# Shared-expert hidden blocks redistributed between GpSimd and VectorE, with the routing-count matmul moved in the TensorE order

A Trainium2 kernel in raw Bass, reviewed for correctness before it was run.

## The reference

~~~python
import numpy as np
import jax
import jax.numpy as jnp
def _softmax(x, axis=-1):
    return jax.nn.softmax(x, axis=axis)
def _gelu(x):
    return jax.nn.gelu(x, approximate=True)
def _silu(x):
    return jax.nn.silu(x)
def _sigmoid(x):
    return jax.nn.sigmoid(x)
def _layernorm(x, axis=-1, eps=1e-05):
    m = jnp.mean(x, axis=axis, keepdims=True)
    v = jnp.var(x, axis=axis, keepdims=True)
    return (x - m) / jnp.sqrt(v + eps)
def _scatter_add(tgt, idx, src, axis=0):
    return tgt.at[idx].add(src)
def _segment_sum(src, seg, n):
    return jax.ops.segment_sum(src, seg, n)
kernel_name = 'mk_seq_postln_d1_jaxref_r4_9d5e8f'
def setup_inputs(seed: int=0):
    np.random.seed(seed)
    _w = jnp.asarray
    def _L0_attn_setup():
        import jax, jax.numpy as jnp
        import numpy as np
        B, S, HID = (1, 1024, 512)
        NH, D = (16, 128)
        RATIO, TOPK, WIN = (4, 8, 128)
        ROPE_DIM = D // 2
        EPS = 1e-06
        NEG = -1e+30
        def rmsnorm(x, w):
            return x * jax.lax.rsqrt(jnp.mean(x * x, axis=-1, keepdims=True) + EPS) * w
        def apply_rope(x, pos):
            half = ROPE_DIM // 2
            inv = 1.0 / 10000.0 ** (jnp.arange(half, dtype=x.dtype) * (2.0 / ROPE_DIM))
            ang = pos.astype(x.dtype)[:, None] * inv[None, :]
            cos, sin = (jnp.cos(ang), jnp.sin(ang))
            x1, x2, rest = (x[..., :half], x[..., half:ROPE_DIM], x[..., ROPE_DIM:])
            return jnp.concatenate([x1 * cos - x2 * sin, x1 * sin + x2 * cos, rest], axis=-1)
        key = jax.random.key(seed)
        ks = jax.random.split(key, 16)
        n = jax.random.normal
        s = 0.02
        return {'hidden_states': n(ks[0], (B, S, HID), jnp.float32), 'Wq': n(ks[1], (HID, NH * D)) * s, 'bq': jnp.zeros((NH * D,)), 'Wcmp': n(ks[2], (HID, 1)) * s, 'bcmp': jnp.zeros((1,)), 'Wk': n(ks[3], (HID, D)) * s, 'bk': jnp.zeros((D,)), 'Wv': n(ks[4], (HID, D)) * s, 'bv': jnp.zeros((D,)), 'Wlk': n(ks[5], (HID, NH * D)) * s, 'blk': jnp.zeros((NH * D,)), 'Wlv': n(ks[6], (HID, NH * D)) * s, 'blv': jnp.zeros((NH * D,)), 'qn_w': jnp.ones((D,)), 'kn_w': jnp.ones((D,)), 'Wo': n(ks[7], (NH * D, HID)) * s, 'bo': jnp.zeros((HID,))}
    _L0_attn_in = _L0_attn_setup()
    def _L0_ffn_setup():
        import jax, jax.numpy as jnp
        import numpy as np
        DIM = 512
        INTER = 352
        E = 16
        TOPK = 4
        G = 4
        TOPK_G = 2
        N_SHARED = 2
        ROUTE_SCALE = 1.0
        INIT_STD = 0.02
        B, S = (1, 512)
        key = jax.random.key(seed)
        ks = jax.random.split(key, 9)
        std = INIT_STD
        x = jax.random.normal(ks[0], (B, S, DIM), jnp.float32)
        gate_w = jax.random.normal(ks[1], (E, DIM), jnp.float32) * std
        expert_bias = jnp.zeros((E,), jnp.float32)
        w1 = jax.random.normal(ks[2], (E, DIM, INTER), jnp.float32) * std
        w3 = jax.random.normal(ks[3], (E, DIM, INTER), jnp.float32) * std
        w2 = jax.random.normal(ks[4], (E, INTER, DIM), jnp.float32) * std
        sh = N_SHARED * INTER
        sw1 = jax.random.normal(ks[5], (DIM, sh), jnp.float32) * std
        sw3 = jax.random.normal(ks[6], (DIM, sh), jnp.float32) * std
        sw2 = jax.random.normal(ks[7], (sh, DIM), jnp.float32) * std
        return {'x': x, 'gate_w': gate_w, 'expert_bias': expert_bias, 'w1': w1, 'w2': w2, 'w3': w3, 'sw1': sw1, 'sw2': sw2, 'sw3': sw3}
    _L0_ffn_in = _L0_ffn_setup()
    _d = {'L0_attn_hidden_states': _L0_attn_in['hidden_states'], 'L0_attn_Wq': _L0_attn_in['Wq'], 'L0_attn_bq': _L0_attn_in['bq'], 'L0_attn_Wcmp': _L0_attn_in['Wcmp'], 'L0_attn_bcmp': _L0_attn_in['bcmp'], 'L0_attn_Wk': _L0_attn_in['Wk'], 'L0_attn_bk': _L0_attn_in['bk'], 'L0_attn_Wv': _L0_attn_in['Wv'], 'L0_attn_bv': _L0_attn_in['bv'], 'L0_attn_Wlk': _L0_attn_in['Wlk'], 'L0_attn_blk': _L0_attn_in['blk'], 'L0_attn_Wlv': _L0_attn_in['Wlv'], 'L0_attn_blv': _L0_attn_in['blv'], 'L0_attn_qn_w': _L0_attn_in['qn_w'], 'L0_attn_kn_w': _L0_attn_in['kn_w'], 'L0_attn_Wo': _L0_attn_in['Wo'], 'L0_attn_bo': _L0_attn_in['bo'], 'L0_ffn_gate_w': _L0_ffn_in['gate_w'], 'L0_ffn_expert_bias': _L0_ffn_in['expert_bias'], 'L0_ffn_w1': _L0_ffn_in['w1'], 'L0_ffn_w2': _L0_ffn_in['w2'], 'L0_ffn_w3': _L0_ffn_in['w3'], 'L0_ffn_sw1': _L0_ffn_in['sw1'], 'L0_ffn_sw2': _L0_ffn_in['sw2'], 'L0_ffn_sw3': _L0_ffn_in['sw3']}
    _x0 = _d['L0_attn_hidden_states']
    _d['L0_attn_hidden_states'] = jax.random.normal(jax.random.fold_in(jax.random.key(seed), 1), (1, 2048, 512), dtype=_x0.dtype)
    del _x0
    return _d
def reference(L0_attn_hidden_states, L0_attn_Wq, L0_attn_bq, L0_attn_Wcmp, L0_attn_bcmp, L0_attn_Wk, L0_attn_bk, L0_attn_Wv, L0_attn_bv, L0_attn_Wlk, L0_attn_blk, L0_attn_Wlv, L0_attn_blv, L0_attn_qn_w, L0_attn_kn_w, L0_attn_Wo, L0_attn_bo, L0_ffn_gate_w, L0_ffn_expert_bias, L0_ffn_w1, L0_ffn_w2, L0_ffn_w3, L0_ffn_sw1, L0_ffn_sw2, L0_ffn_sw3):
    def _L0_attn_ref(hidden_states, Wq, bq, Wcmp, bcmp, Wk, bk, Wv, bv, Wlk, blk, Wlv, blv, qn_w, kn_w, Wo, bo):
        import jax, jax.numpy as jnp
        import numpy as np
        B, S, HID = (1, 1024, 512)
        NH, D = (16, 128)
        RATIO, TOPK, WIN = (4, 8, 128)
        ROPE_DIM = D // 2
        EPS = 1e-06
        NEG = -1e+30
        def rmsnorm(x, w):
            return x * jax.lax.rsqrt(jnp.mean(x * x, axis=-1, keepdims=True) + EPS) * w
        def apply_rope(x, pos):
            half = ROPE_DIM // 2
            inv = 1.0 / 10000.0 ** (jnp.arange(half, dtype=x.dtype) * (2.0 / ROPE_DIM))
            ang = pos.astype(x.dtype)[:, None] * inv[None, :]
            cos, sin = (jnp.cos(ang), jnp.sin(ang))
            x1, x2, rest = (x[..., :half], x[..., half:ROPE_DIM], x[..., ROPE_DIM:])
            return jnp.concatenate([x1 * cos - x2 * sin, x1 * sin + x2 * cos, rest], axis=-1)
        Bq, Sq, _ = hidden_states.shape
        C = Sq // RATIO
        scale = 1.0 / jnp.sqrt(jnp.float32(D))
        pos = jnp.arange(Sq)
        q = (hidden_states @ Wq + bq).reshape(Bq, Sq, NH, D).transpose(0, 2, 1, 3)
        q = apply_rope(rmsnorm(q, qn_w), pos)
        w_log = (hidden_states @ Wcmp + bcmp).reshape(Bq, C, RATIO)
        w_cmp = jax.nn.softmax(w_log, axis=-1)
        entries = jnp.einsum('bcr,bcrh->bch', w_cmp, hidden_states.reshape(Bq, C, RATIO, HID))
        block_ends = jnp.arange(1, C + 1) * RATIO - 1
        ck = apply_rope(rmsnorm(entries @ Wk + bk, kn_w), block_ends)
        cv = entries @ Wv + bv
        sc = jnp.einsum('bhsd,bcd->bhsc', q, ck) * scale
        causal = block_ends[None, None, None, :] <= pos[None, None, :, None]
        sc = jnp.where(causal, sc, NEG)
        tv, ti = jax.lax.top_k(sc, TOPK)
        sel = (tv > NEG / 2).astype(sc.dtype)
        m = jnp.max(tv, axis=-1, keepdims=True)
        e = jnp.exp(tv - m) * sel
        pw = e / jnp.maximum(e.sum(axis=-1, keepdims=True), 1e-09)
        v_g = cv[jnp.arange(Bq)[:, None, None, None], ti]
        ctx_sparse = jnp.einsum('bhsk,bhskd->bhsd', pw, v_g)
        lk = apply_rope(rmsnorm((hidden_states @ Wlk + blk).reshape(Bq, Sq, NH, D).transpose(0, 2, 1, 3), kn_w), pos)
        lv = (hidden_states @ Wlv + blv).reshape(Bq, Sq, NH, D).transpose(0, 2, 1, 3)
        nc = Sq // WIN
        qc = q.reshape(Bq, NH, nc, WIN, D)
        def windowize(x):
            prev = jnp.pad(x, ((0, 0), (0, 0), (WIN, 0), (0, 0)))[:, :, :-WIN].reshape(Bq, NH, nc, WIN, D)
            cur = x.reshape(Bq, NH, nc, WIN, D)
            return jnp.concatenate([prev, cur], axis=3)
        kw, vw = (windowize(lk), windowize(lv))
        i = jnp.arange(WIN)[:, None]
        j = jnp.arange(2 * WIN)[None, :]
        rel = i + WIN - j
        band = (rel >= 0) & (rel <= WIN)
        kpos_ok = jnp.arange(nc)[:, None, None] * WIN - WIN + j[None] >= 0
        mask = band[None] & kpos_ok
        sl = jnp.einsum('bhcqd,bhckd->bhcqk', qc, kw) * scale
        sl = jnp.where(mask[None, None], sl, NEG)
        pl = jax.nn.softmax(sl, axis=-1)
        ctx_local = jnp.einsum('bhcqk,bhckd->bhcqd', pl, vw).reshape(Bq, NH, Sq, D)
        merged = (ctx_sparse + ctx_local) * 0.5
        out = merged.transpose(0, 2, 1, 3).reshape(Bq, Sq, NH * D) @ Wo + bo
        return out
    def _L0_ffn_ref(x, gate_w, expert_bias, w1, w2, w3, sw1, sw2, sw3):
        import jax, jax.numpy as jnp
        import numpy as np
        DIM = 512
        INTER = 352
        E = 16
        TOPK = 4
        G = 4
        TOPK_G = 2
        N_SHARED = 2
        ROUTE_SCALE = 1.0
        INIT_STD = 0.02
        B, S = (1, 512)
        b, s, d = x.shape
        T = b * s
        xf = x.reshape(T, d)
        scores = jax.nn.sigmoid(xf @ gate_w.T)
        original_scores = scores
        scores = scores + expert_bias
        sg = scores.reshape(T, G, E // G)
        group_scores = sg.max(axis=-1)
        _, gidx = jax.lax.top_k(group_scores, TOPK_G)
        gmask = jnp.zeros((T, G), bool).at[jnp.arange(T)[:, None], gidx].set(True)
        masked = jnp.where(gmask[:, :, None], sg, -jnp.inf).reshape(T, E)
        _, idx = jax.lax.top_k(masked, TOPK)
        w = jnp.take_along_axis(original_scores, idx, axis=1)
        w = w / jnp.sum(w, axis=-1, keepdims=True)
        w = w * ROUTE_SCALE
        cw = jnp.zeros((T, E), x.dtype).at[jnp.arange(T)[:, None], idx].add(w)
        h = jax.nn.silu(jnp.einsum('td,edh->teh', xf, w1)) * jnp.einsum('td,edh->teh', xf, w3)
        y = jnp.einsum('teh,ehd,te->td', h, w2, cw)
        z = jax.nn.silu(xf @ sw1) * (xf @ sw3) @ sw2
        return (y + z).reshape(b, s, d)
    x = L0_attn_hidden_states
    x = _layernorm(x + _L0_attn_ref(x, L0_attn_Wq, L0_attn_bq, L0_attn_Wcmp, L0_attn_bcmp, L0_attn_Wk, L0_attn_bk, L0_attn_Wv, L0_attn_bv, L0_attn_Wlk, L0_attn_blk, L0_attn_Wlv, L0_attn_blv, L0_attn_qn_w, L0_attn_kn_w, L0_attn_Wo, L0_attn_bo), axis=-1)
    x = _layernorm(x + _L0_ffn_ref(x, L0_ffn_gate_w, L0_ffn_expert_bias, L0_ffn_w1, L0_ffn_w2, L0_ffn_w3, L0_ffn_sw1, L0_ffn_sw2, L0_ffn_sw3), axis=-1)
    return x
_drawn_inputs = setup_inputs
def setup_inputs(seed=0):
    import zlib
    import numpy as np
    out = dict(_drawn_inputs(seed))
    spreads = {'L0_attn_bq': (0.0, 0.372),
     'L0_attn_bk': (0.0, 0.375),
     'L0_attn_bv': (0.0, 0.1),
     'L0_attn_blk': (0.0, 0.8),
     'L0_attn_blv': (0.0, 0.1),
     'L0_attn_qn_w': (1.0, 0.6),
     'L0_attn_kn_w': (1.0, 0.6),
     'L0_attn_bo': (0.0, 0.1),
     'L0_ffn_expert_bias': (0.0, 0.416)}
    factors = {'L0_ffn_gate_w': 3.775, 'L0_ffn_w1': 2.803, 'L0_ffn_w2': 2.745, 'L0_ffn_w3': 2.745}
    for name, (base, spread) in spreads.items():
        noise = np.random.default_rng([zlib.crc32(name.encode()), seed]).standard_normal(out[name].shape)
        drawn = base * np.exp(spread * noise) if base else spread * noise
        out[name] = jnp.asarray(drawn.astype(out[name].dtype))
    for name, factor in factors.items():
        out[name] = (out[name] * factor).astype(out[name].dtype)
    return out
~~~

## The kernel before

This version passed the check below.

Parts that the change does not touch are left out, as marked.

~~~python
from contextlib import ExitStack
import numpy as np
import concourse.bass as bass
from concourse import mybir
F32 = mybir.dt.float32
F32R = mybir.dt.float32r
BF16 = mybir.dt.bfloat16
I32 = mybir.dt.int32
U32 = mybir.dt.uint32
ALU = mybir.AluOpType
ACT = mybir.ActivationFunctionType
AX = mybir.AxisListType
P = 128
S = 2048
HID = 512
KC = HID // P
NH = 16
D = 128
NT = S // P
RATIO = 4
C = S // RATIO
CB = C // P
EPT = P // RATIO
TOPK = 8
ROT = D // 4
CH = 512
NCH = S // CH
TPC = CH // P
EPS = 1e-6
LN_EPS = 1e-5
NEG = -1e30
FLOOR = -1e29
TAKEN = 3e38
INTER = 352
HB = 3
E = 16
NSH = 2
EG = 4
G = E // EG
PICK = 4
PICK_G = 2
MAXT = PICK * NT + E + 2
EARLY = NCH - 1
RING = 3
WCOLS = 2 * KC * INTER + HB * HID
HEAD_COLS = 3 * KC * D + 2 + D
def hb_rows(b):
    return min(P, INTER - b * P)
def wait_for(eng, sem, count):
    if isinstance(count, int) and count <= 0:
        return
    eng.wait_ge(sem, count)
def build(nc, t):
    ctx = ExitStack()
    with ctx:
        def sb(name, shape, dt=F32, stack=ctx):
            return stack.enter_context(nc.sbuf_tensor(name, shape, dt))
        def sem(name, stack=ctx):
            return stack.enter_context(nc.semaphore(name))
        bank = [ctx.enter_context(nc.psum_tensor(f"bank{i}", [P, CH], F32)) for i in range(8)]
        acc = sb("acc", [P, NT, HID])
        ident = sb("ident", [P, P])
        xs = nc.dram_tensor("slots_in", [MAXT * P, HID], F32, kind="Internal").ap()
        ys = nc.dram_tensor("slots_out", [MAXT * P, HID], F32, kind="Internal").ap()
# ... lines 65 to 73 left out
def attention(nc, t, bank, xT, acc, ident, slots_dram, zero_sem, zero_count, sb, sem, sb_for):
# ... lines 75 to 88 left out
    with s1:
        compress(nc, t, bank, xT, acc, ident, ones, half, band, diag, identb, cosk, cosq, sin,
                 norm_w, ckT, cv, wh, w_in, lambda n, s, d=F32: sb_for(n, s, d, s1),
                 lambda n: s1.enter_context(nc.semaphore(n)))
    heads(nc, t, bank, xT, acc, ident, slots_dram, zero_sem, zero_count, ones, half, band, diag, identb, cosk, cosq, sin,
          ckT, cv, wh, w_in, sb, sem)
def compress(nc, t, bank, xT, acc, ident, ones, half, band, diag, identb, cosk, cosq, sin,
# ... lines 96 to 116 left out
    POOL_TILES = 3
# ... lines 118 to 126 left out
    with nc.Block() as block:
# ... lines 128 to 216 left out
        def _(dve):
# ... lines 218 to 232 left out
            dve.wait_ge(wstep, 3)
            dve.tensor_tensor(w4, w4, gmax[:, :].unsqueeze(2).to_broadcast([NT, EPT, RATIO]), ALU.subtract).then_inc(wstep, 1)
            dve.wait_ge(wexp, 1)
            dve.tensor_reduce(gsum[:, :], w4, AX.X, ALU.add).then_inc(wstep, 1)
# ... lines 237 to 277 left out
def heads(nc, t, bank, xT, acc, ident, slots_dram, zero_sem, zero_count, ones, half, band, diag, identb, cosk, cosq, sin,
# ... lines 279 to 305 left out
    SSQ = 2 * P
# ... lines 307 to 381 left out
    def pe_scores(pe, n, h, par, tile):
# ... lines 383 to 389 left out
        pe.matmul(b_local[:, local_cols(tile)], q, kT[par][:, max(tile - 1, 0) * P:(tile + 1) * P],
                  start=True, stop=True).then_inc(s_scores, 1)
    def pe_turn(pe, n, tile):
        pe.wait_ge(s_prob, n + 1)
# ... lines 394 to 410 left out
    def pe_out(pe, i, n, tile):
# ... lines 412 to 418 left out
        three_products(pe, b_out[:, :], (odd_hi[:, tile % 2, :], odd_lo[:, tile % 2, :]),
                       (wo_hi[:, 1, :], wo_lo[:, 1, :]), False, True).then_inc(s_out, 1)
    def pe_pair(pe, i, first=False, last=False):
        for j in range(2 * NT):
            n, par, tile = i * 32 + j, j // NT, j % NT
# ... lines 424 to 447 left out
    def dve_unit(dve, h, par, u):
# ... lines 449 to 464 left out
        else:
# ... lines 466 to 472 left out
            keys = kT[par][:, tiles.start * P:tiles.stop * P]
            dve.tensor_tensor(keys, keys, src[:, 2 * P:4 * P], ALU.mult).then_inc(s_uvec, 1)
    def dve_nfac(dve, h, par):
        dve.wait_ge(s_rstd, h * 2 + 2)
        dve.tensor_scalar(nfac[par][:, :], qfac[par][:, :], -1.0, None, ALU.mult).then_inc(s_nfac, 1)
    def dve_ctx(dve, n, par, tile):
        dve.wait_ge(s_ctxc, n + 1)
        dve.tensor_tensor(ctx_half(even_lo, odd_lo, par, tile), b_ctx[:, 0:P],
                          ctx_half(even_hi, odd_hi, par, tile).bitcast(F32), ALU.subtract).then_inc(s_ctxl, 1)
    def dve_wo(dve, i):
        dve.wait_ge(s_woh, i + 1)
        dve.tensor_tensor(wo_lo[:, :, :], wo[:, :, :], wo_hi[:, :, :].bitcast(F32), ALU.subtract).then_inc(s_wol, 1)
    def dve_step(dve, i, n, par, tile, ms_of, ctx_of):
        b, w, lc = tile % 2, width(tile), local_cols(tile)
# ... lines 487 to 511 left out
    def dve_acc(dve, i, tile):
        dve.wait_ge(s_out, i * 16 + (tile + 1))
        dve.tensor_tensor(acc[:, tile, :], acc[:, tile, :], b_out[:, :], ALU.add).then_inc(s_acc, 1)
    def dve_pair(dve, i, first=False, last=False):
        for j in range(2 * NT):
            n, par, tile = i * 32 + j, j // NT, j % NT
# ... lines 518 to 532 left out
    def act_square(act, h, par, u):
        act.wait_ge(s_unit, h * 16 + (u + 1))
        act.activation(square[u % 2][:, :], b_unit[u % 2][:, :], ACT.Square,
                       bias=bias_col(par, 1 if u < 4 else 0)).then_inc(s_square, 1)
    def act_probT(act, n, tile):
        act.wait_ge(s_turn, n + 1)
# ... lines 539 to 554 left out
    def act_wo(act, i):
        act.wait_ge(wo_in, i * 16 + 16)
        wait_for(act, s_out, i * 16)
        act.copy(wo_hi[:, :, :], wo[:, :, :]).then_inc(s_woh, 1)
    def act_pair(act, i, first=False, last=False):
        for j in range(2 * NT):
            n, par, tile = i * 32 + j, j // NT, j % NT
# ... lines 562 to 575 left out
    def pool_rstd(pool, h, par, which):
        pool.wait_ge(s_ms, h * 2 + (which + 1))
        src, dst = (kms, krstd) if which == 0 else (qms, qfac)
        pool.tensor_tensor(dst[par][:, :], src[:, :], half[:, 0:NT], ALU.pow).then_inc(s_rstd, 1)
    def pool_prob(pool, n, tile):
        b, w = tile % 2, width(tile)
# ... lines 582 to 584 left out
        pool.tensor_scalar(prob[b][:, 0:w], prob[b][:, 0:w], share[b][:, 0:1], 1.0, ALU.mult,
                           ALU.mult).then_inc(s_prob, 1)
    def pool_pair(pool, i, first=False, last=False):
        for j in range(2 * NT):
            n, par, tile = i * 32 + j, j // NT, j % NT
# ... lines 590 to 596 left out
    NP = NH // 2
    with nc.Block() as block:
        @block.sync
        def _(sp):
            def load_head(h, par):
                wait_for(sp, s_uvec, h * 16 - 16)
                sp.dma_start(wh[par][:, :], t["wh"][h, :, :] if isinstance(h, int)
                             else t["wh"][bass.ds(h, 1), :, :].rearrange("o p c -> (o p) c")).then_inc(w_in[par], 16)
            def load_wo(i):
                wait_for(sp, s_wol, i)
                rows = t["Wo"][0:2 * D, :] if isinstance(i, int) and i == 0 else t["Wo"][bass.ds(i * (2 * D), 2 * D), :]
                sp.dma_start(wo[:, :, :], rows.rearrange("(a d) n -> d a n", a=2)).then_inc(wo_in, 16)
            sp.wait_ge(s_zero, 1)
# ... lines 610 to 622 left out
        def _(pe):
# ... lines 624 to 629 left out
            pe.wait_ge(s_ms, 2)
            pe_pair(pe, 0, first=True)
            with pe.Fori(1, NP - 1) as i:
                pe_pair(pe, i)
            pe_pair(pe, NP - 1, last=True)
            n = NH * NT
            pe_turn(pe, n - 1, NT - 1)
# ... lines 637 to 640 left out
        def _(dve):
# ... lines 642 to 645 left out
            dve_nfac(dve, 0, 0)
            dve_pair(dve, 0, first=True)
            with dve.Fori(1, NP - 1) as i:
                dve_pair(dve, i)
            dve_pair(dve, NP - 1, last=True)
            dve_ctx(dve, NH * NT - 2, 1, NT - 2)
            dve_acc(dve, NP - 1, NT - 2)
# ... lines 653 to 655 left out
        def _(act):
            for u in range(8):
                act_square(act, 0, 0, u)
            act_pair(act, 0, first=True)
            with act.Fori(1, NP - 1) as i:
                act_pair(act, i)
            act_pair(act, NP - 1, last=True)
            n = NH * NT
            act_probT(act, n - 1, NT - 1)
            act_ctx(act, n - 1, 1, NT - 1)
        @block.gpsimd
        def _(pool):
# ... lines 668 to 672 left out
            pool_rstd(pool, 0, 0, 1)
            pool_pair(pool, 0, first=True)
            with pool.Fori(1, NP - 1) as i:
                pool_pair(pool, i)
            pool_pair(pool, NP - 1, last=True)
def feed_forward(nc, t, bank, acc, ident, xs, ys, zeroed, sb_in, sem_in):
    whole = ExitStack()
# ... lines 680 to 704 left out
def first_norm_and_split(nc, t, acc, mv, rstd, neghalf, stats, whi, wlo, sb, sem):
    st = ExitStack()
    with st:
        PARTS = 4
        NP = NSH * PARTS
# ... lines 710 to 716 left out
        with nc.Block() as block:
# ... lines 718 to 733 left out
            def _(dve):
# ... lines 735 to 743 left out
                for i in range(NP):
                    dve.wait_ge(s_hi, i + 1)
                    dve.tensor_tensor(wlo[:, i // PARTS, cols(i)], staged[:, i, :],
                                      whi[:, i // PARTS, cols(i)].bitcast(F32), ALU.subtract)
def three_products(pe, out, hi_lo_w, hi_lo_x, first, last):
    (wh_, wl_), (xh_, xl_) = hi_lo_w, hi_lo_x
    pe.matmul(out, wl_, xh_, start=first, stop=False)
    pe.matmul(out, wh_, xl_, start=False, stop=False)
    return pe.matmul(out, wh_, xh_, start=False, stop=last)
# ... lines 753 to 758 left out
def route_and_shared(nc, t, bank, acc, ident, xs, zeroed, mv, rstd, slots, pick_w, tile_expert, first_tile,
                     whi, wlo, sb, sem):
    DVE_FROM = 2
    assert EARLY == DVE_FROM + 1
    AT_ONCE = 3
    st = ExitStack()
    with st:
        raw = [sb(f"raw{i}", [P, CH], F32, st) for i in range(3)]
        up3 = [sb(f"up3_{i}", [P, CH], F32, st) for i in range(2)]
        shared = sb("shared", [P, DVE_FROM * TPC, HID], F32, st)
        gateT = sb("gateT", [P, KC, E], F32, st)
        ebias = sb("ebias", [P, E], F32, st)
# ... lines 771 to 776 left out
        picked = sb("picked", [P, NT, E], F32, st)
        pickedb = sb("pickedb", [P, NT, E], BF16, st)
        trib = sb("trib", [P, 2, P], BF16, st)
        tri = sb("tri", [P, 2, P], F32, st)
        before = [sb(f"before{i}", [P, NT, E], F32, st) for i in range(2)]
        slotf = sb("slotf", [P, NT, E], F32, st)
        load = sb("load", [P, E], F32, st)
        ramp = sb("ramp", [P, MAXT], F32, st)
        tiles = [sb(f"tiles{i}", [P, E], F32, st) for i in range(2)]
        by16 = sb("by16", [P, E, E], F32, st)
        byt = sb("byt", [P, MAXT, E], F32, st)
        texp = sb("texp", [P, MAXT], F32, st)
        slot4 = sb("slot4", [P, NT, PICK], F32, st)
        csum = sb("csum", [P, NT], F32, st)
        xhi = [sb(f"xhi{i}", [P, KC, CH], F32R, st) for i in range(1)]
        xlo = [sb(f"xlo{i}", [P, KC, CH], F32R, st) for i in range(1)]
        gate = [sb(f"gate{i}", [P, CH], F32, st) for i in range(2)]
        hid = [sb(f"hid{i}", [P, CH], F32, st) for i in range(2)]
        hhi = sb("hhi", [P, NSH * HB, CH], F32R, st)
        hlo = sb("hlo", [P, NSH * HB, CH], F32R, st)
        g_in, s_turned, s_raw, s_logits, s_sig, s_r, s_pick, s_count, s_slots, s_scat = (sem(x, st) for x in (
            "gate_in", "x1_turned", "x1_raw", "gate_done", "sig_done", "router_step", "picked_done",
            "counts_done", "slots_done", "scatter_done"))
        s_xt, s_xhi, s_xlo, s_up, s_silu, s_hid, s_hhi, s_hlo, s_y = (sem(x, st) for x in (
            "sh_xt", "sh_xhi", "sh_xlo", "sh_up", "sh_silu", "sh_hid", "sh_hhi", "sh_hlo", "sh_y"))
        s_norm, s_yc = sem("ln1_done", st), sem("sh_y_copied", st)
        NB = NSH * HB
        gate_bank = (bank[0], bank[1], bank[6])
        def gate_group(q):
            return range(max(q, 0) * AT_ONCE, min((q + 1) * AT_ONCE, NT))
        def y_bank(m):
            return bank[6 + m % 2] if m < DVE_FROM * TPC else (bank[6], bank[7], bank[0], bank[1])[m % TPC]
        def low_of_x(eng, c, k):
            eng.wait_ge(s_xhi, c * KC + k + 1)
            src = bank[k % 2] if c >= DVE_FROM else raw[k % 2]
            eng.tensor_tensor(xlo[0][:, k, :], src[:, :], xhi[0][:, k, :].bitcast(F32), ALU.subtract).then_inc(s_xlo, 1)
        def hidden(eng, n, q):
            rows = hb_rows(q % HB)
            eng.wait_ge(s_silu, n + 1)
            src = bank[4 + q % 2] if n >= DVE_FROM * NB else up3[n % 2]
            eng.tensor_tensor(hid[n % 2][0:rows, :], gate[n % 2][0:rows, :], src[0:rows, :], ALU.mult).then_inc(s_hid, 1)
        def low_of_hidden(eng, n, q):
            rows = hb_rows(q % HB)
            eng.wait_ge(s_hhi, n + 1)
            eng.tensor_tensor(hlo[0:rows, q, :], hid[n % 2][0:rows, :], hhi[0:rows, q, :].bitcast(F32),
                              ALU.subtract).then_inc(s_hlo, 1)
        def chunk_halves(eng, c):
            for k in range(KC):
                low_of_x(eng, c, k)
            for q in range(NB):
                n = c * NB + q
                hidden(eng, n, q)
                low_of_hidden(eng, n, q)
        with nc.Block() as block:
            @block.sync
            def _(sp):
                sp.dma_start(gateT[:, :, :], t["gateT"].rearrange("(k p) e -> p k e", p=P)).then_inc(g_in, 16)
                sp.dma_start(ebias[:, :], t["ebias"].broadcast_to([P, E])).then_inc(g_in, 16)
                sp.dma_start(tri[:, :, :], t["tri"]).then_inc(g_in, 16)
                sp.dma_start(ramp[:, :], t["ramp"].broadcast_to([P, MAXT])).then_inc(g_in, 16)
            @block.tensor
            def _(pe):
                def gate_logits(n):
                    pe.wait_ge(s_raw, n + 1)
                    for k in range(KC):
                        mm = pe.matmul(bank[7][:, n * E:(n + 1) * E], raw[n % 3][:, k * P:(k + 1) * P], gateT[:, k, :],
                                       start=(k == 0), stop=(k == KC - 1))
                    return mm
                def gate_turn(n):
                    pe.wait_ge(s_norm, n + 1)
                    wait_for(pe, s_raw, n - 2)
                    for k in range(KC):
                        mm = pe.transpose(gate_bank[n % 3][:, k * P:(k + 1) * P], acc[:, n, k * P:(k + 1) * P], ident[:, :])
                    mm.then_inc(s_turned, 1)
                def turn(c, k):
                    if c < DVE_FROM:
                        wait_for(pe, s_xhi, c * KC + k)
                    else:
                        pe.wait_ge(s_xlo, c * KC + k - 1)
                    b = k % 2 if c >= DVE_FROM else 0
                    pe.wait_ge(s_norm, (c + 1) * TPC)
                    for i in range(TPC):
                        mm = pe.transpose(bank[b][:, i * P:(i + 1) * P], acc[:, c * TPC + i, k * P:(k + 1) * P],
                                          ident[:, :])
                    mm.then_inc(s_xt, 1)
                def up(c, q):
                    n = c * NB + q
                    s, b = divmod(q, HB)
                    rows = hb_rows(b)
                    if q == 0:
                        pe.wait_ge(s_xlo, (c + 1) * KC)
                    wait_for(pe, s_hid, n - 1)
                    for w in range(2):
                        for k in range(KC):
                            at = w13_cols(w, k)[0] + b * P
                            mm = three_products(pe, bank[2 + 2 * w + q % 2][0:rows, :],
                                                (whi[:, s, at:at + rows], wlo[:, s, at:at + rows]),
                                                (xhi[0][:, k, :], xlo[0][:, k, :]), k == 0, k == KC - 1)
                    mm.then_inc(s_up, 1)
                def down(c):
                    pe.wait_ge(s_hlo, (c + 1) * NB)
                    for i in range(TPC):
                        m = c * TPC + i
                        wait_for(pe, s_yc, min(m - 1, DVE_FROM * TPC))
                        for q in range(NB):
                            s, b = divmod(q, HB)
                            rows = hb_rows(b)
                            lo_, hi_ = w2_cols(b)
                            cols = slice(i * P, (i + 1) * P)
                            mm = three_products(pe, y_bank(m)[:, :],
                                                (hhi[0:rows, q, cols], hlo[0:rows, q, cols]),
                                                (whi[0:rows, s, lo_:hi_], wlo[0:rows, s, lo_:hi_]),
                                                q == 0, q == NB - 1)
                        mm.then_inc(s_y, 1)
                for k in range(KC):
                    turn(0, k)
                pe.wait_ge(g_in, 64)
                for c in range(EARLY):
                    for q in range(NB):
                        up(c, q)
                        if c == 0:
                            for n in gate_group(q - 1):
                                last = gate_logits(n)
                            for n in gate_group(q):
                                gate_turn(n)
                        if c == 1 and q == 1:
                            pe.wait_ge(s_pick, 1)
                            picks = pickedb[:, :, :].rearrange("p n e -> p (n e)")
                            pe.matmul(bank[1][:, 0:NT * E], trib[:, 0, :], picks, start=True, stop=True)
                            pe.matmul(bank[1][:, NT * E:2 * NT * E], trib[:, 1, :], picks,
                                      start=True, stop=True).then_inc(s_count, 1)
                    if c == 0:
                        for n in gate_group(NB - 1):
                            last = gate_logits(n)
                        last.then_inc(s_logits, 1)
                    if c + 1 == DVE_FROM:
                        pe.wait_ge(s_count, 2)
                    if c + 1 < EARLY:
                        for k in range(KC):
                            turn(c + 1, k)
                    if c == 0:
                        pe.wait_ge(s_sig, 1)
                    down(c)
            @block.scalar
            def _(act):
                def x_high(c):
                    for k in range(KC):
                        act.wait_ge(s_xt, c * KC + k + 1)
                        wait_for(act, s_up, c * NB)
                        b = k % 2 if c >= DVE_FROM else 0
                        if c < DVE_FROM:
                            wait_for(act, s_xlo, c * KC + k - 1)
                            act.copy(raw[k % 2][:, :], bank[b][:, :])
                        act.copy(xhi[0][:, k, :], bank[b][:, :]).then_inc(s_xhi, 1)
                x_high(0)
                for c in range(EARLY):
                    for q in range(NB):
                        n = c * NB + q
                        rows = hb_rows(q % HB)
                        act.wait_ge(s_up, n + 1)
                        if c < DVE_FROM:
                            act.copy(up3[n % 2][0:rows, :], bank[4 + q % 2][0:rows, :])
                        act.activation(gate[n % 2][0:rows, :], bank[2 + q % 2][0:rows, :], ACT.Silu).then_inc(s_silu, 1)
                        act.wait_ge(s_hid, n + 1)
                        wait_for(act, s_y, c * TPC)
                        act.copy(hhi[0:rows, q, :], hid[n % 2][0:rows, :]).then_inc(s_hhi, 1)
                        if c == 0:
                            for m in gate_group(q):
                                act.wait_ge(s_turned, m + 1)
                                act.copy(raw[m % 3][:, :], gate_bank[m % 3][:, :]).then_inc(s_raw, 1)
                    if c == 0:
                        act.wait_ge(s_logits, 1)
                        act.activation(sig[:, :, :], bank[7][:, 0:NT * E].rearrange("p (n e) -> p n e", e=E),
                                       ACT.Sigmoid).then_inc(s_sig, 1)
                    if c + 1 < EARLY:
                        x_high(c + 1)
                    if c < DVE_FROM:
                        for m in range(c * TPC, (c + 1) * TPC):
                            act.wait_ge(s_y, m + 1)
                            act.copy(shared[:, m, :], y_bank(m)[:, :]).then_inc(s_yc, 1)
            @block.gpsimd
            def _(pool):
                for c in range(DVE_FROM):
                    chunk_halves(pool, c)
                pool.wait_ge(s_slots, 1)
                for z in zeroed:
                    pool.wait_ge(*z)
                for n in range(NT):
                    for k in range(PICK):
                        pool.indirect_dma_start(xs[:, :], bass.IndirectOffsetOnAxis(ap=slots[:, n, k:k + 1], axis=0),
                                                acc[:, n, :], None, bounds_check=MAXT * P - 1,
                                                oob_is_err=False).then_inc(s_scat, 16)
                pool.wait_ge(s_scat, 16 * NT * PICK)
            @block.vector
            def _(dve):
                count = [0]
                def then(ins):
                    count[0] += 1
                    ins.then_inc(s_r, 1)
                    dve.wait_ge(s_r, count[0])
                def prefix(bufs, total, axis_view):
                    a, shift = 0, 1
                    while shift < total:
                        x, y = axis_view(bufs[a]), axis_view(bufs[1 - a])
                        then(dve.tensor_copy(y[:, 0:shift, :], x[:, 0:shift, :]))
# ... lines 982 to 984 left out
                for n in range(NT):
                    dve.tensor_scalar(acc[:, n, :], acc[:, n, :], mv[:, n, 0:1], rstd[:, n:n + 1],
                                      ALU.subtract, ALU.mult).then_inc(s_norm, 1)
                dve.wait_ge(g_in, 64)
                then(dve.tensor_copy(trib[:, :, :], tri[:, :, :]))
                dve.wait_ge(s_sig, 1)
                then(dve.tensor_tensor(choice[:, :, :], sig[:, :, :], ebias[:, :].unsqueeze(1).to_broadcast([P, NT, E]),
# ... lines 992 to 1025 left out
                then(dve.tensor_scalar(picked[:, :, :], rank[:, :, :], float(PICK), None, ALU.is_lt))
                dve.tensor_copy(pickedb[:, :, :], picked[:, :, :]).then_inc(s_pick, 1)
                then(dve.tensor_tensor(sig[:, :, :], sig[:, :, :], picked[:, :, :], ALU.mult))
                then(dve.tensor_reduce(csum[:, :], sig[:, :, :], AX.X, ALU.add))
                then(dve.reciprocal(csum[:, :], csum[:, :]))
                then(dve.tensor_tensor(sig[:, :, :], sig[:, :, :], csum[:, :].unsqueeze(2).to_broadcast([P, NT, E]),
                                       ALU.mult))
                dve.wait_ge(s_count, 1)
                ne = lambda b: b[:, :, :]
                within, sums = (bank[1][:, x * NT * E:(x + 1) * NT * E].rearrange("p (n e) -> p n e", e=E) for x in range(2))
                then(dve.tensor_copy(before[0][:, :, :], sums))
                full = prefix(before, NT, ne)
                then(dve.tensor_copy(load[:, :], full[:, NT - 1, :]))
                then(dve.tensor_tensor(full[:, :, :], full[:, :, :], sums, ALU.subtract))
                then(dve.tensor_tensor(full[:, :, :], full[:, :, :], within, ALU.add))
                dve.nop().then_inc(s_count, 1)
                then(dve.tensor_scalar(texp[:, 0:E], ramp[:, 0:E], float(P), None, ALU.mult))
                then(dve.tensor_tensor(by16[:, :, :], load[:, :].unsqueeze(2).to_broadcast([P, E, E]),
# ... lines 1044 to 1046 left out
                then(dve.tensor_copy(load[:, :], tiles[0][:, :]))
                upto = prefix(tiles, E, lambda b: b[:, :].unsqueeze(2))
                then(dve.tensor_scalar(upto[:, :], upto[:, :], 1.0, None, ALU.add))
                then(dve.tensor_copy(first_tile[:, E:E + 1], upto[:, E - 1:E]))
                then(dve.tensor_tensor(upto[:, :], upto[:, :], load[:, :], ALU.subtract))
                then(dve.tensor_copy(first_tile[:, 0:E], upto[:, :]))
                then(dve.tensor_tensor(byt[:, :, :], ramp[:, :].unsqueeze(2).to_broadcast([P, MAXT, E]),
                                       upto[:, :].unsqueeze(1).to_broadcast([P, MAXT, E]), ALU.is_ge))
                then(dve.tensor_reduce(texp[:, :], byt[:, :, :], AX.X, ALU.add))
                then(dve.tensor_scalar(texp[:, :], texp[:, :], -1.0, 0.0, ALU.add, ALU.max))
                then(dve.tensor_copy(tile_expert[:, :], texp[:, :]))
                then(dve.tensor_scalar(upto[:, :], upto[:, :], float(P), None, ALU.mult))
                then(dve.tensor_tensor(slotf[:, :, :], full[:, :, :], upto[:, :].unsqueeze(1).to_broadcast([P, NT, E]),
                                       ALU.add))
                for k in range(PICK):
                    then(dve.tensor_scalar(cmp[:, :, :], rank[:, :, :], float(k), None, ALU.is_equal))
                    dve.tensor_tensor(choice[:, :, :], cmp[:, :, :], sig[:, :, :], ALU.mult)
                    then(dve.tensor_tensor(picked[:, :, :], cmp[:, :, :], slotf[:, :, :], ALU.mult))
                    dve.tensor_reduce(slot4[:, :, k:k + 1], picked[:, :, :], AX.X, ALU.add)
                    then(dve.tensor_reduce(pick_w[:, :, k:k + 1], choice[:, :, :], AX.X, ALU.add))
                dve.tensor_copy(slots[:, :, :], slot4[:, :, :]).then_inc(s_slots, 1)
                for c in range(DVE_FROM, EARLY):
                    chunk_halves(dve, c)
                dve.wait_ge(s_scat, 16 * NT * PICK)
                dve.wait_ge(s_yc, DVE_FROM * TPC)
                dve.tensor_tensor(acc[:, 0:DVE_FROM * TPC, :], acc[:, 0:DVE_FROM * TPC, :], shared[:, :, :], ALU.add)
                for m in range(DVE_FROM * TPC, EARLY * TPC):
                    dve.wait_ge(s_y, m + 1)
                    dve.tensor_tensor(acc[:, m, :], acc[:, m, :], y_bank(m)[:, :], ALU.add)
def routed(nc, t, bank, ident, xs, ys, tile_expert, first_tile, whi, wlo, sb, sem):
    st = ExitStack()
    with st:
        staged = [sb(f"staged{i}", [P, WCOLS], F32, st) for i in range(2)]
        x = sb("xslot", [P, HID], F32, st)
        xhi = sb("xshi", [P, KC, P], F32R, st)
        xlo = sb("xslo", [P, KC, P], F32R, st)
        gate = sb("sgate", [P, INTER], F32, st)
        hid = sb("shid", [P, INTER], F32, st)
        hhi = sb("shhi", [P, HB, P], F32R, st)
        hlo = sb("shlo", [P, HB, P], F32R, st)
        y = sb("yslot", [P, HID], F32, st)
        st_in = [sem("staged_even", st), sem("staged_odd", st)]
        s_w_dve = sem("w_ready_dve", st)
        x_in, y_out = sem("xslot_in", st), sem("yslot_out", st)
        s_hi_act, s_hi_dve, s_w, s_xt, s_u1, s_u3, s_ht, s_dn, s_xhi, s_silu, s_hhi, s_y, s_xlo, s_h, s_hlo = (
            sem(n, st) for n in ("w_hi_act", "w_hi_dve", "w_ready", "m_xt", "m_up1", "m_up3", "m_ht", "m_down",
                                 "m_xhi", "m_silu", "m_hhi", "m_y", "m_xlo", "m_h", "m_hlo"))
        b_xt, b_ht, b_u1, b_u3, b_dn = bank[0], bank[1], bank[2], bank[3], bank[4]
        parts = {"act": slice(0, WCOLS // 2), "dve": slice(WCOLS // 2, WCOLS)}
        QUARTERS = 4
        LAST = E + NSH - 1
        s_last = sem("w_last_high", st)
        def quarter(q):
            return slice(q * WCOLS // QUARTERS, (q + 1) * WCOLS // QUARTERS)
        def first_of(eng, e):
            return eng.value_load(first_tile[0:1, e:e + 1], min_val=e + 1, max_val=MAXT - 1)
        def split_high(eng, copy, e, which, s_hi):
            if e >= RING:
                free_at = first_of(eng, e - RING + 1)
                eng.wait_ge(s_dn, free_at)
            eng.wait_ge(st_in[e % 2], 16 * QUARTERS * (e // 2 + 1))
            copy(whi[:, e % RING, parts[which]], staged[e % 2][:, parts[which]]).then_inc(s_hi, 1)
        def split_last(dve, e):
            dve.wait_ge(s_hi_dve, e + 1)
            cols = quarter(QUARTERS - 1)
            dve.tensor_tensor(wlo[:, e % RING, cols], staged[e % 2][:, cols], whi[:, e % RING, cols].bitcast(F32),
                              ALU.subtract).then_inc(s_w_dve, 1)
        def flat(w):
            return w[:, :, :].rearrange("p s c -> p (s c)")
        with nc.Block() as block:
            @block.sync
            def _(sp):
                def load(g):
                    r = g * P if isinstance(g, int) else sp.snap(g * P)
                    if not isinstance(g, int):
                        sp.wait_ge(s_xt, g - 1)
# ... lines 1123 to 1127 left out
            def _(pool):
# ... lines 1129 to 1134 left out
                for e in range(E + 1):
                    pool.wait_ge(s_hi_act, e + 1)
                    pool.wait_ge(s_hi_dve, e + 1)
                    for q in range(QUARTERS - 1):
                        pool.tensor_tensor(wlo[:, e % RING, quarter(q)], staged[e % 2][:, quarter(q)],
                                           whi[:, e % RING, quarter(q)].bitcast(F32), ALU.subtract).then_inc(s_w, 1)
                        if q and e + 2 < E + NSH:
                            pool.wait_ge(s_w, e * (QUARTERS - 1) + q)
                            stage(e + 2, q - 1)
                    if e + 2 < E + NSH:
# ... lines 1145 to 1147 left out
                        stage(e + 2, QUARTERS - 1)
                end = first_of(pool, E)
                pool.wait_ge(y_out, end * 16 + 16)
                pool.wait_ge(x_in, end * 16)
            @block.tensor
            def _(pe):
# ... lines 1154 to 1160 left out
                def up(g, w, slot):
                    if w == 0:
                        pe.wait_ge(s_xlo, g)
                    else:
                        pe.wait_ge(s_h, g)
                    dst = (b_u1, b_u3)[w][:, 0:INTER]
# ... lines 1167 to 1177 left out
                def down(g):
                    e = pe.value_load(tile_expert[0:1, bass.ds(g - 1, 1)], min_val=0, max_val=E - 1)
                    at = pe.snap((e % RING) * WCOLS)
                    pe.wait_ge(s_hlo, g)
                    for b in range(HB):
                        rows = hb_rows(b)
# ... lines 1184 to 1188 left out
                for e in range(E):
                    pe.wait_ge(s_w, (e + 1) * (QUARTERS - 1))
                    pe.wait_ge(s_w_dve, e + 1)
                    with pe.Fori(first_of(pe, e), first_of(pe, e + 1)) as g:
# ... lines 1193 to 1196 left out
                        down(g)
                end = first_of(pe, E)
                turn_hidden(end)
                down(end)
            @block.scalar
            def _(act):
# ... lines 1203 to 1219 left out
                for e in range(E):
                    split_high(act, act.copy, e + 1, "act", s_hi_act)
                    with act.Fori(first_of(act, e), first_of(act, e + 1)) as g:
# ... lines 1223 to 1226 left out
                        y_store(g)
                end = first_of(act, E)
                h_high(end)
                y_store(end)
                act.wait_ge(st_in[LAST % 2], 16 * QUARTERS * (LAST // 2 + 1))
                for q in range(QUARTERS):
                    act.copy(whi[:, LAST % RING, quarter(q)], staged[LAST % 2][:, quarter(q)]).then_inc(s_last, 1)
            @block.vector
            def _(dve):
                def x_low(g):
                    dve.wait_ge(s_xhi, g)
                    dve.tensor_tensor(xlo[:, :, :], b_xt[:, :].rearrange("p (k t) -> p k t", k=KC),
                                      xhi[:, :, :].bitcast(F32), ALU.subtract).then_inc(s_xlo, 1)
                def h_low(g):
                    dve.wait_ge(s_hhi, g)
                    dve.tensor_tensor(hlo[:, 0:2, :], b_ht[:, 0:2 * P].rearrange("p (b t) -> p b t", b=2),
                                      hhi[:, 0:2, :].bitcast(F32), ALU.subtract)
                    rows = hb_rows(2)
                    dve.tensor_tensor(hlo[0:rows, 2, :], b_ht[0:rows, 2 * P:3 * P],
                                      hhi[0:rows, 2, :].bitcast(F32), ALU.subtract).then_inc(s_hlo, 1)
                dve.memset(hid[:, :], 0.0).then_inc(s_h, 1)
                dve.memset(y[:, :], 0.0).then_inc(y_out, 16)
# ... lines 1249 to 1265 left out
def combine(nc, t, bank, acc, ident, ys, slots, pick_w, mv, rstd, neghalf, stats, whi, wlo, sb, sem):
    st = ExitStack()
    with st:
        NG = 3
        NB = NSH * HB
        LATE = EARLY * TPC
# ... lines 1272 to 1288 left out
        with nc.Block() as block:
            @block.tensor
            def _(pe):
# ... lines 1292 to 1298 left out
                for q in range(NB):
# ... lines 1300 to 1308 left out
                    mm.then_inc(s_up, 1)
                pe.wait_ge(s_hlo, NB)
                for i in range(TPC):
                    cols = slice(i * P, (i + 1) * P)
# ... lines 1313 to 1362 left out
            def _(dve):
# ... lines 1364 to 1367 left out
                def late_block(q):
# ... lines 1369 to 1373 left out
                    dve.tensor_tensor(hlo[0:rows, q, :], hid[q % 2][0:rows, :], hhi[0:rows, q, :].bitcast(F32),
                                      ALU.subtract).then_inc(s_hlo, 1)
                for k in range(KC):
                    dve.wait_ge(s_xhi, k + 1)
                    dve.tensor_tensor(xlo[:, k, :], bank[k % 2][:, :], xhi[:, k, :].bitcast(F32),
                                      ALU.subtract).then_inc(s_xlo, 1)
                for n in range(NT):
                    if n >= LATE:
# ... lines 1382 to 1407 left out
def kernel(**inputs):
# ... lines 1409 to 1447 left out
    t = {n: nc.dram_tensor(f"in_{n}", v.shape, F32, kind="ExternalInput").ap() for n, v in arrays.items()}
    out = nc.dram_tensor("out", [1, S, HID], F32, kind="ExternalOutput").ap()
# ... lines 1450 to 1454 left out
~~~

## The change

GpSimd computed the hidden product and its low half for all twelve blocks of the first two token chunks, which delays the scatter it must issue afterwards. The change gives the last two of those blocks to VectorE. VectorE runs them straight after publishing the slots and reads the up projection from PSUM, so ScalarE no longer copies it for those blocks. The expert-count matmul now runs right after the first chunk's down projection, so VectorE finishes routing sooner. A second semaphore counts the low halves that VectorE produces.

~~~diff
--- before.py
+++ after.py
@@ -798,10 +798,11 @@
             "gate_in", "x1_turned", "x1_raw", "gate_done", "sig_done", "router_step", "picked_done",
             "counts_done", "slots_done", "scatter_done"))
         s_xt, s_xhi, s_xlo, s_up, s_silu, s_hid, s_hhi, s_hlo, s_y = (sem(x, st) for x in (
             "sh_xt", "sh_xhi", "sh_xlo", "sh_up", "sh_silu", "sh_hid", "sh_hhi", "sh_hlo", "sh_y"))
-        s_norm, s_yc = sem("ln1_done", st), sem("sh_y_copied", st)
+        s_norm, s_yc, s_hlo_dve = sem("ln1_done", st), sem("sh_y_copied", st), sem("sh_hlo_dve", st)
         NB = NSH * HB
+        POOL_BLOCKS = DVE_FROM * NB - 2
         gate_bank = (bank[0], bank[1], bank[6])
         def gate_group(q):
             return range(max(q, 0) * AT_ONCE, min((q + 1) * AT_ONCE, NT))
         def y_bank(m):
@@ -812,22 +813,25 @@
             eng.tensor_tensor(xlo[0][:, k, :], src[:, :], xhi[0][:, k, :].bitcast(F32), ALU.subtract).then_inc(s_xlo, 1)
         def hidden(eng, n, q):
             rows = hb_rows(q % HB)
             eng.wait_ge(s_silu, n + 1)
-            src = bank[4 + q % 2] if n >= DVE_FROM * NB else up3[n % 2]
+            src = bank[4 + q % 2] if n >= POOL_BLOCKS else up3[n % 2]
+            if n == POOL_BLOCKS:
+                eng.wait_ge(s_hlo, n)
             eng.tensor_tensor(hid[n % 2][0:rows, :], gate[n % 2][0:rows, :], src[0:rows, :], ALU.mult).then_inc(s_hid, 1)
         def low_of_hidden(eng, n, q):
             rows = hb_rows(q % HB)
             eng.wait_ge(s_hhi, n + 1)
             eng.tensor_tensor(hlo[0:rows, q, :], hid[n % 2][0:rows, :], hhi[0:rows, q, :].bitcast(F32),
-                              ALU.subtract).then_inc(s_hlo, 1)
-        def chunk_halves(eng, c):
+                              ALU.subtract).then_inc(s_hlo if n < POOL_BLOCKS else s_hlo_dve, 1)
+        def hidden_blocks(eng, first, end):
+            for n in range(first, end):
+                hidden(eng, n, n % NB)
+                low_of_hidden(eng, n, n % NB)
+        def chunk_halves(eng, c, end):
             for k in range(KC):
                 low_of_x(eng, c, k)
-            for q in range(NB):
-                n = c * NB + q
-                hidden(eng, n, q)
-                low_of_hidden(eng, n, q)
+            hidden_blocks(eng, c * NB, end)
         with nc.Block() as block:
             @block.sync
             def _(sp):
                 sp.dma_start(gateT[:, :, :], t["gateT"].rearrange("(k p) e -> p k e", p=P)).then_inc(g_in, 16)
@@ -873,9 +877,10 @@
                                                 (whi[:, s, at:at + rows], wlo[:, s, at:at + rows]),
                                                 (xhi[0][:, k, :], xlo[0][:, k, :]), k == 0, k == KC - 1)
                     mm.then_inc(s_up, 1)
                 def down(c):
-                    pe.wait_ge(s_hlo, (c + 1) * NB)
+                    pe.wait_ge(s_hlo, min((c + 1) * NB, POOL_BLOCKS))
+                    wait_for(pe, s_hlo_dve, (c + 1) * NB - POOL_BLOCKS)
                     for i in range(TPC):
                         m = c * TPC + i
                         wait_for(pe, s_yc, min(m - 1, DVE_FROM * TPC))
                         for q in range(NB):
@@ -898,14 +903,8 @@
                             for n in gate_group(q - 1):
                                 last = gate_logits(n)
                             for n in gate_group(q):
                                 gate_turn(n)
-                        if c == 1 and q == 1:
-                            pe.wait_ge(s_pick, 1)
-                            picks = pickedb[:, :, :].rearrange("p n e -> p (n e)")
-                            pe.matmul(bank[1][:, 0:NT * E], trib[:, 0, :], picks, start=True, stop=True)
-                            pe.matmul(bank[1][:, NT * E:2 * NT * E], trib[:, 1, :], picks,
-                                      start=True, stop=True).then_inc(s_count, 1)
                     if c == 0:
                         for n in gate_group(NB - 1):
                             last = gate_logits(n)
                         last.then_inc(s_logits, 1)
@@ -916,8 +915,14 @@
                             turn(c + 1, k)
                     if c == 0:
                         pe.wait_ge(s_sig, 1)
                     down(c)
+                    if c == 0:
+                        pe.wait_ge(s_pick, 1)
+                        picks = pickedb[:, :, :].rearrange("p n e -> p (n e)")
+                        pe.matmul(bank[1][:, 0:NT * E], trib[:, 0, :], picks, start=True, stop=True)
+                        pe.matmul(bank[1][:, NT * E:2 * NT * E], trib[:, 1, :], picks,
+                                  start=True, stop=True).then_inc(s_count, 1)
             @block.scalar
             def _(act):
                 def x_high(c):
                     for k in range(KC):
@@ -933,9 +938,9 @@
                     for q in range(NB):
                         n = c * NB + q
                         rows = hb_rows(q % HB)
                         act.wait_ge(s_up, n + 1)
-                        if c < DVE_FROM:
+                        if n < POOL_BLOCKS:
                             act.copy(up3[n % 2][0:rows, :], bank[4 + q % 2][0:rows, :])
                         act.activation(gate[n % 2][0:rows, :], bank[2 + q % 2][0:rows, :], ACT.Silu).then_inc(s_silu, 1)
                         act.wait_ge(s_hid, n + 1)
                         wait_for(act, s_y, c * TPC)
@@ -956,9 +961,9 @@
                             act.copy(shared[:, m, :], y_bank(m)[:, :]).then_inc(s_yc, 1)
             @block.gpsimd
             def _(pool):
                 for c in range(DVE_FROM):
-                    chunk_halves(pool, c)
+                    chunk_halves(pool, c, min((c + 1) * NB, POOL_BLOCKS))
                 pool.wait_ge(s_slots, 1)
                 for z in zeroed:
                     pool.wait_ge(*z)
                 for n in range(NT):
@@ -1064,10 +1069,11 @@
                     then(dve.tensor_tensor(picked[:, :, :], cmp[:, :, :], slotf[:, :, :], ALU.mult))
                     dve.tensor_reduce(slot4[:, :, k:k + 1], picked[:, :, :], AX.X, ALU.add)
                     then(dve.tensor_reduce(pick_w[:, :, k:k + 1], choice[:, :, :], AX.X, ALU.add))
                 dve.tensor_copy(slots[:, :, :], slot4[:, :, :]).then_inc(s_slots, 1)
+                hidden_blocks(dve, POOL_BLOCKS, DVE_FROM * NB)
                 for c in range(DVE_FROM, EARLY):
-                    chunk_halves(dve, c)
+                    chunk_halves(dve, c, (c + 1) * NB)
                 dve.wait_ge(s_scat, 16 * NT * PICK)
                 dve.wait_ge(s_yc, DVE_FROM * TPC)
                 dve.tensor_tensor(acc[:, 0:DVE_FROM * TPC, :], acc[:, 0:DVE_FROM * TPC, :], shared[:, :, :], ALU.add)
                 for m in range(DVE_FROM * TPC, EARLY * TPC):
~~~

## The check

The check is the build for the chip, then a run in the instruction-level simulator with its race detector on. The run must end, and the outputs must be finite and agree with the reference within bounds. The ways it can end:

A. it passes
B. a data race: two accesses to the same memory (SBUF, PSUM or DRAM) that nothing orders, a PSUM bank conflict among them
C. a semaphore race: a wait that different increments can meet, or an increment or clear that is not ordered with a wait and can change what the wait sees
D. deadlock or hang: instructions wait on each other for ever, whether the build finds the cycle, the simulator stops, or the run times out
E. NaN or inf turns up in an output or on the way
F. wrong values: finite, but they differ from the reference by more than the check allows
G. a read of memory that was never written or still holds another tile's data, or an access out of bounds
H. the build refuses the kernel: no space, an operand or instruction that the hardware rules do not allow, or a check of the builder such as low-precision accumulation
I. the chip stops the program with an error

## The review, before the run

Constants: `NB` = 6, `DVE_FROM` = 2, `EARLY` = 3, so `POOL_BLOCKS` = 10. GpSimd runs blocks 0–5 and 6–9. VectorE runs 10 and 11, then 12–17.

**Low-half counts.** `s_hlo` is raised only by GpSimd and ends at 10. `s_hlo_dve` is raised only by VectorE and reaches 2 after chunk 1 and 8 after chunk 2.
- `down(0)` waits for `s_hlo` 6, and `wait_for` skips the count of -4.
- `down(1)` waits for 10 and 2; `down(2)` waits for 10 and 8.
- All are reachable, and each covers exactly the blocks it reads.

**`hid` at the handover (least trust).** Block 10 on VectorE overwrites `hid[0]`, which GpSimd's `low_of_hidden(8)` reads. Block 11 overwrites `hid[1]`, read by `low_of_hidden(9)`.
- These were accesses of one engine and now cross engines.
- `if n == POOL_BLOCKS: eng.wait_ge(s_hlo, n)` requires all ten GpSimd low halves first.
- ScalarE's reads of `hid` for blocks 8 and 9 precede those low halves through `s_hhi`.
- From block 12 on, both users are on VectorE and reuse is ordered through `s_hid` and `s_silu`, the pattern chunk 2 already used.

**`s_hid` raised by two engines.** VectorE's 11th increment needs `s_silu` 11. ScalarE reaches that only after `act.wait_ge(s_hid, n + 1)` with n = 9, and `s_hlo` 10 implies the same. The increments are therefore totally ordered, and no wait for 10 or less can be met by VectorE's in place of GpSimd's.

**PSUM banks 2–5.** Blocks 10 and 11 read banks 4 and 5 directly.
- `s_silu` follows `s_up`, so the data is there and ScalarE has finished that block's PSUM read.
- Up block 11 uses banks 3 and 5 while VectorE reads bank 4.
- Up block 12 reuses bank 4 behind `s_hid` ≥ 11, and block 13 reuses bank 5 behind ≥ 12.
- `n < POOL_BLOCKS` in ScalarE matches `n >= POOL_BLOCKS` in `hidden`, so no stale `up3` is read.
- Each product has one PSUM input.

**Bank 1.** The count matmul now follows `down(0)`.
- The last gate transpose in bank 1 is tile 13. ScalarE's copy of it is awaited by `gate_logits(13)` through `s_raw` ≥ 14.
- `turn(1, k)` uses bank 0 only, and `down(0)` uses banks 6 and 7.
- VectorE reads bank 1 after `s_count` 1. TensorE rewrites it in `turn(2, 1)` after `s_count` 2, which the `nop` posts after all three reads.

**Deadlock.**
- TensorE's earlier `s_pick` wait needs the router, which needs `s_sig`, posted before `down(0)`.
- The visible router code waits on nothing from chunk 1. The omitted lines are untouched.
- VectorE then waits for `s_silu` 11 and `s_hlo` 10. Up blocks 10 and 11 need only `s_hid` 9 and 10, both from GpSimd.
- ScalarE's block 10 needs `s_hid` 11 from VectorE, which has already passed its `s_count` wait.
- `turn(2, 2)` needs `s_xlo` 9 from VectorE, after blocks 10 and 11. Their up products precede every `turn(2, k)` in TensorE order. `x_high(2)` follows blocks 10 and 11 in ScalarE order. No cycle.

**`hhi`, `hlo` and `gate`.**
- ScalarE waits for `s_y` 4 and then 8 before rewriting `hhi`, and `low_of_hidden` follows `s_hhi`. The previous chunk's down reads are therefore over.
- `gate[0]` for block 10 is rewritten after `s_hid` 10.

**`xhi` and `xlo`.** `x_high(2)` waits for `s_up` 12, behind up block 6's `s_xlo` 8. GpSimd's reads and TensorE's reads are finished by then.

**Scatter.** The additions to `acc` come only after `s_scat` 1024, and `slots` is published before the moved blocks.

**Shapes and numerics.** Block 10 has 128 rows and block 11 has 96, used on both sides. All operands start at partition 0. The arithmetic is the same fp32 multiply and subtract without an intermediate copy. No SBUF is added, only one semaphore. Both `chunk_halves` call sites pass the new argument.

Chances: A 94%, B 2%, C 1.5%, D 1%, E 0.2%, F 0.5%, G 0.3%, H 0.4%, I 0.1%.
Forecast: A.

## The result

The version passed the check.

## An earlier try

An earlier version of this change failed with a semaphore race:

~~~text
SemaphoreRace: DVE (I-9872) waits for semaphore $186 sh_hlo >= 10, which can be met by Pool (I-9397) (incremented it to 10) and also by DVE (I-9869) (incremented it to 11): on hardware the wait may pass after either.
~~~

From that version to this one:

~~~diff
--- before.py
+++ after.py
@@ -793,42 +793,42 @@
         gate = [sb(f"gate{i}", [P, CH], F32, st) for i in range(2)]
         hid = [sb(f"hid{i}", [P, CH], F32, st) for i in range(2)]
         hhi = sb("hhi", [P, NSH * HB, CH], F32R, st)
         hlo = sb("hlo", [P, NSH * HB, CH], F32R, st)
         g_in, s_turned, s_raw, s_logits, s_sig, s_r, s_pick, s_count, s_slots, s_scat = (sem(x, st) for x in (
             "gate_in", "x1_turned", "x1_raw", "gate_done", "sig_done", "router_step", "picked_done",
             "counts_done", "slots_done", "scatter_done"))
         s_xt, s_xhi, s_xlo, s_up, s_silu, s_hid, s_hhi, s_hlo, s_y = (sem(x, st) for x in (
             "sh_xt", "sh_xhi", "sh_xlo", "sh_up", "sh_silu", "sh_hid", "sh_hhi", "sh_hlo", "sh_y"))
-        s_norm, s_yc = sem("ln1_done", st), sem("sh_y_copied", st)
+        s_norm, s_yc, s_hlo_dve = sem("ln1_done", st), sem("sh_y_copied", st), sem("sh_hlo_dve", st)
         NB = NSH * HB
         POOL_BLOCKS = DVE_FROM * NB - 2
         gate_bank = (bank[0], bank[1], bank[6])
         def gate_group(q):
             return range(max(q, 0) * AT_ONCE, min((q + 1) * AT_ONCE, NT))
         def y_bank(m):
             return bank[6 + m % 2] if m < DVE_FROM * TPC else (bank[6], bank[7], bank[0], bank[1])[m % TPC]
         def low_of_x(eng, c, k):
             eng.wait_ge(s_xhi, c * KC + k + 1)
             src = bank[k % 2] if c >= DVE_FROM else raw[k % 2]
             eng.tensor_tensor(xlo[0][:, k, :], src[:, :], xhi[0][:, k, :].bitcast(F32), ALU.subtract).then_inc(s_xlo, 1)
         def hidden(eng, n, q):
             rows = hb_rows(q % HB)
             eng.wait_ge(s_silu, n + 1)
             src = bank[4 + q % 2] if n >= POOL_BLOCKS else up3[n % 2]
-            if POOL_BLOCKS <= n < POOL_BLOCKS + 2:
-                eng.wait_ge(s_hlo, n - 1)
+            if n == POOL_BLOCKS:
+                eng.wait_ge(s_hlo, n)
             eng.tensor_tensor(hid[n % 2][0:rows, :], gate[n % 2][0:rows, :], src[0:rows, :], ALU.mult).then_inc(s_hid, 1)
         def low_of_hidden(eng, n, q):
             rows = hb_rows(q % HB)
             eng.wait_ge(s_hhi, n + 1)
             eng.tensor_tensor(hlo[0:rows, q, :], hid[n % 2][0:rows, :], hhi[0:rows, q, :].bitcast(F32),
-                              ALU.subtract).then_inc(s_hlo, 1)
+                              ALU.subtract).then_inc(s_hlo if n < POOL_BLOCKS else s_hlo_dve, 1)
         def hidden_blocks(eng, first, end):
             for n in range(first, end):
                 hidden(eng, n, n % NB)
                 low_of_hidden(eng, n, n % NB)
         def chunk_halves(eng, c, end):
             for k in range(KC):
                 low_of_x(eng, c, k)
             hidden_blocks(eng, c * NB, end)
         with nc.Block() as block:
@@ -872,19 +872,20 @@
                     wait_for(pe, s_hid, n - 1)
                     for w in range(2):
                         for k in range(KC):
                             at = w13_cols(w, k)[0] + b * P
                             mm = three_products(pe, bank[2 + 2 * w + q % 2][0:rows, :],
                                                 (whi[:, s, at:at + rows], wlo[:, s, at:at + rows]),
                                                 (xhi[0][:, k, :], xlo[0][:, k, :]), k == 0, k == KC - 1)
                     mm.then_inc(s_up, 1)
                 def down(c):
-                    pe.wait_ge(s_hlo, (c + 1) * NB)
+                    pe.wait_ge(s_hlo, min((c + 1) * NB, POOL_BLOCKS))
+                    wait_for(pe, s_hlo_dve, (c + 1) * NB - POOL_BLOCKS)
                     for i in range(TPC):
                         m = c * TPC + i
                         wait_for(pe, s_yc, min(m - 1, DVE_FROM * TPC))
                         for q in range(NB):
                             s, b = divmod(q, HB)
                             rows = hb_rows(b)
                             lo_, hi_ = w2_cols(b)
                             cols = slice(i * P, (i + 1) * P)
                             mm = three_products(pe, y_bank(m)[:, :],
~~~

## Which parts matter

Each of these was run through the same check:

- the change without its part at lines 902 to 920 (from `if c == 1 and q == 1:`) of the kernel before: passed the check

## Why

The riskiest place is the handover of `hid` from GpSimd to VectorE.

**What can collide.** `hid` has two buffers, chosen by `n % 2`. VectorE's block 10 overwrites `hid[0]` after GpSimd's block 8, and its block 11 overwrites `hid[1]` after block 9.

The sharper hazard is block 11 against GpSimd's `low_of_hidden` for block 9. ScalarE posts `s_hhi` for block 9 and goes straight on to block 10, so neither `s_silu` nor `s_hhi` shows that GpSimd has finished that subtraction.

**What orders it.** `if n == POOL_BLOCKS:` followed by `eng.wait_ge(s_hlo, n)` holds VectorE until `s_hlo` is 10. Only GpSimd raises `s_hlo`, because the increment is `.then_inc(s_hlo if n < POOL_BLOCKS else s_hlo_dve, 1)`. Ten therefore means that blocks 0 to 9 are finished.

**The earlier try decides.** There VectorE waited for `s_hlo` at `n - 1`, which is 9 before block 10 and 10 before block 11, and both engines raised the one semaphore. The count could stand at 9 with GpSimd's block 9 still reading `hid[1]`. VectorE's own block 10 could then bring it to 10 and let block 11 overwrite that buffer.

The detector named this: the wait for 10 "can be met by Pool (I-9397) (incremented it to 10) and also by DVE (I-9869) (incremented it to 11)". The final version differs in two ways: one full wait at the handover, and a second semaphore. Either might suffice alone; neither was run alone.

**A shared semaphore that is sound.** Both engines still raise `s_hid`. VectorE's first increment is the 11th, and it comes after `s_silu` 11 and after `s_hlo` 10. Each implies that GpSimd's ten are in, so the increments come in one order. The passing run agrees.

**The consumer.** `down(c)` waits for `min((c + 1) * NB, POOL_BLOCKS)` on `s_hlo`, which is 6, 10, 10. On `s_hlo_dve` it waits for -4 (skipped), 2 and 8. Had the old wait for 12 stayed on `s_hlo`, which ends at 10, TensorE would never pass `down(1)` (not run).

**The source of the up product.** ScalarE copies to `up3` where `n < POOL_BLOCKS`, and `hidden` reads PSUM where `n >= POOL_BLOCKS`. A `hidden` still switching at `DVE_FROM * NB` would read block 8's old `up3` at block 10 (not run). Bank 4 is rewritten by up block 12, which waits for `s_hid` 11, and bank 5 by block 13, which waits for 12.

**The moved count matmul.** Leaving that part out passed, so correctness rests on it in neither direction. At its new place bank 1 is free: its last gate tile is 13, whose copy `gate_logits` awaits, and `turn(1, k)` uses bank 0 only. VectorE's reads end before the `nop` raises `s_count` to 2, because `then` makes VectorE wait for each of them to complete (the `nop` alone would not show it), and TensorE waits for that before it turns chunk 2.

**No cycle.** In TensorE order, `s_sig`, `down(0)` and the `s_pick` wait precede the count matmul, which precedes chunk 1's up products. In VectorE order, `s_pick` precedes the `s_count` wait, and blocks 10 and 11 come after `s_slots`. Moving the matmul behind `down(1)` would close a loop (not run). TensorE would stand at the `s_count` 2 wait before chunk 2's turns, while VectorE stood at its `s_count` 1 wait, which only that later matmul could meet.

**Not settled.** No run shows whether the change is faster. The router lines left out were not read, though the pass covers them.

## On a chip

The simulator pass says nothing of whether the redistribution gains time on a chip. The Trainium skill, in "SBUF — State Buffer", says that a VectorE instruction with two SBUF inputs and a GpSimd instruction that reads SBUF exclude each other on a shared port; the moved `low_of_hidden` has two such inputs, but VectorE runs it after `s_hlo` 10, when GpSimd has no tensor work left in this block, only the scatter's DMAs. Whether issuing those contends with it was not measured. No chip run is shown.

## The review in hindsight

The forecast was right. The deciding step was "`s_hlo` is raised only by GpSimd and ends at 10", together with the handover wait that "requires all ten GpSimd low halves first". The earlier try failed at exactly this place, which the review named as deserving the least trust. Its argument that the `s_hid` increments are "totally ordered" was also needed, since that semaphore still has two incrementers.

One real weakness is that the review lists `hid[0]` and `hid[1]` as equal risks. Block 8's read already precedes GpSimd's `hidden` for block 9 in GpSimd's own order, and ScalarE waits for that product through `s_hid` 10. The pair with no other order is GpSimd's block 9 against VectorE's block 11. Working that pair out would have shown why a per-block wait for `n - 1` on a shared count is unsafe here and why the final form is not.

## What to carry to other kernels

When work on a rotating buffer moves partway from one engine to another, find the last reads of the old engine and check that the new engine's wait can be met by those reads alone. If both engines raise the semaphore waited on, the new engine's own increment can stand in for the missing one, as the earlier try showed. Where a semaphore has two incrementers, check for each wait which increments can meet it; with `s_hid` here, the second engine's first increment is ordered after all of the first engine's. After splitting a count over two semaphores, recompute every consumer's threshold for each trip.
